# A change to a kernel

A Trainium2 kernel in Tile for eight cores. Each change is traced through the code before it is run; then its result is given, and at the end why.

## The inputs

From the reference program:

~~~python
kernel_name = 'mk_cond_resid_d4_seqx_r4_f61d52'
~~~

The reference program's inputs, by name, type and shape, before any split over the cores:

~~~text
x: bfloat16 [8, 256, 512]
cond_2048: bfloat16 [8, 512]
L0_cond_Wq: bfloat16 [256, 256]
L0_cond_Wk: bfloat16 [256, 256]
L0_cond_Wv: bfloat16 [256, 256]
L0_cond_b: bfloat16 [1]
L1_cond_W_emb: bfloat16 [512, 1024]
L1_cond_b_emb: bfloat16 [1024]
L1_cond_g_norm: bfloat16 [512]
L1_cond_W_qkv: bfloat16 [512, 1536]
L1_cond_g_q: bfloat16 [32]
L1_cond_g_k: bfloat16 [32]
L1_cond_W_out: bfloat16 [512, 512]
L2_cond_W_ih: bfloat16 [512, 1536]
L2_cond_W_hh: bfloat16 [512, 1536]
L2_cond_b_ih: bfloat16 [1536]
L2_cond_b_hh: bfloat16 [1536]
L3_cond_rms_weight: bfloat16 [512]
L3_cond_Wk: bfloat16 [512, 512]
L3_cond_Wo: bfloat16 [512, 512]
L3_cond_ln_gamma: bfloat16 [512]
L3_cond_ln_beta: bfloat16 [512]
~~~

## The kernel

This version passes the check below. Lines that stand in the diff are not repeated here, as marked.

~~~python
# ... lines 1 to 3 stand in the diff
from concourse.masks import make_identity
from concourse.replica_groups import get_cc_xor_peer_info
F32 = mybir.dt.float32
BF = mybir.dt.bfloat16
AF = mybir.ActivationFunctionType
OP = mybir.AluOpType
AX = mybir.AxisListType
# ... lines 11 to 16 stand in the diff
    nc = tc.nc
    PSUM = bass.MemoryType.PSUM
    pid = nc.sync.partition_id()
# ... lines 20 to 31 stand in the diff
        for i, nm in enumerate(("Wk", "Wq", "Wv")):
            t = wp.tile([P, 2, 256], BF, name="n" + nm)
            nc.scalar.dma_start(out=t[:], in_=ins["L0_cond_" + nm][:].rearrange("(a p) c -> p a c", p=P))
            wn[nm] = t
        cond = ins["cond_2048"]
        mask_b = wp.tile([P, 512], BF, name="mask_b")
        nc.sync.dma_start(out=mask_b[:], in_=cond[bass.ds(pid, 1), :].to_broadcast([P, 512]))
        b_row = wp.tile([1, 1], BF, name="b_row")
        nc.scalar.dma_start(out=b_row[:], in_=ins["L0_cond_b"][:].unsqueeze(0))
        cond_col = wp.tile([P, 4], BF, name="cond_col")
        nc.sync.dma_start(out=cond_col[:], in_=cond[bass.ds(pid, 1), :].rearrange("o (k p) -> p (o k)", p=P))
        def col(name, n, key):
            t = wp.tile([P, n], BF, name=name)
            nc.scalar.dma_start(out=t[:], in_=key.rearrange("(k p) -> p k", p=P))
            return t
        def wide(name, key, n, eng):
            t = wp.tile([P, 4, n], BF, name=name)
            eng.dma_start(out=t[:], in_=ins[key][:].rearrange("(k p) n -> p k n", p=P))
            return t
        ident = wp.tile([P, P], BF, name="ident")
        make_identity(nc, ident[:])
        b_emb = col("b_emb", 8, ins["L1_cond_b_emb"][:])
        g_norm = col("g_norm", 4, ins["L1_cond_g_norm"][:])
        gq = wp.tile([P, 1], BF, name="gq")
        gk = wp.tile([P, 1], BF, name="gk")
        W_emb = wide("W_emb", "L1_cond_W_emb", 1024, nc.sync)
        for t, k in ((gq, "L1_cond_g_q"), (gk, "L1_cond_g_k")):
            for j in range(4):
                nc.sync.dma_start(out=t[32 * j:32 * j + 32, :], in_=ins[k][:].unsqueeze(1))
        W_qkv = wide("W_qkv", "L1_cond_W_qkv", 1536, nc.sync)
        Wk3 = wide("Wk3", "L3_cond_Wk", 512, nc.sync)
        Wo3 = wide("Wo3", "L3_cond_Wo", 512, nc.sync)
        W_out = wide("W_out", "L1_cond_W_out", 512, nc.sync)
        bias_full = wp.tile([P, 2048], BF, name="bias_full")
        nc.gpsimd.memset(bias_full[:], 0.0)
        bi_row = wp.tile([1, 1024], BF, name="bi_row")
        nc.sync.dma_start(out=bi_row[:], in_=ins["L2_cond_b_ih"][0:1024].unsqueeze(0))
        nc.sync.dma_start(out=bias_full[0:1, 0:1536], in_=ins["L2_cond_b_hh"][:].unsqueeze(0))
        nc.sync.dma_start(out=bias_full[0:1, 1536:2048], in_=ins["L2_cond_b_ih"][1024:1536].unsqueeze(0))
        W_ih = wide("W_ih", "L2_cond_W_ih", 1536, nc.sync)
        W_hh = wide("W_hh", "L2_cond_W_hh", 1536, nc.sync)
        qcol = wp.tile([P, 4], BF, name="qcol")
        nc.sync.dma_start(out=qcol[:], in_=cond[1, :].rearrange("(k p) -> p k", p=P))
        rmsw = wp.tile([P, 4], BF, name="rmsw")
        nc.sync.dma_start(out=rmsw[:], in_=ins["L3_cond_rms_weight"][:].rearrange("(k p) -> p k", p=P))
        gam = wp.tile([P, 512], BF, name="gam")
        nc.sync.dma_start(out=gam[:], in_=ins["L3_cond_ln_gamma"][:].unsqueeze(0).to_broadcast([P, 512]))
        bet = wp.tile([P, 512], BF, name="bet")
        nc.sync.dma_start(out=bet[:], in_=ins["L3_cond_ln_beta"][:].unsqueeze(0).to_broadcast([P, 512]))
        one_row = wp.tile([P, 512], BF, name="one_row")
        comb = wp.tile([P, 512], BF, name="comb")
        e16 = wp.tile([P, 4, 32], BF, name="e16")
        wT = {}
        for nm in ("Wk", "Wq"):
            wT[nm] = wp.tile([P, 2, 16, 32], BF, name="T" + nm)
        nc.vector.memset(wT["Wk"][:], 0.0)
        nc.gpsimd.memset(wT["Wq"][:], 0.0)
        nc.vector.memset(comb[:], 0.0)
        nc.vector.memset(e16[:], 0.0)
        nc.vector.memset(e16[0:1, :, 16:17], 1.0)
        nc.vector.memset(one_row[:], 0.0)
        nc.vector.memset(one_row[0:1, :], 1.0)
        eps6 = wp.tile([P, 1], F32, name="eps6")
        nc.vector.memset(eps6[:], 1e-6)
        Va = wp.tile([P, 4, 16, 17], BF, name="Va")
        nc.gpsimd.memset(Va[:, :, :, 16:17], 1.0)
        ones_bf = wp.tile([P, P], BF, name="ones_bf")
        nc.gpsimd.memset(ones_bf[:], 1.0)
        ones_f = wp.tile([P, P], F32, name="ones_f")
        nc.gpsimd.memset(ones_f[:], 1.0)
        blk = wp.tile([P, 4], BF, name="blk")
        nc.gpsimd.memset(blk[:], 0.0)
        for j in range(4):
            nc.gpsimd.memset(blk[32 * j:32 * j + 32, j:j + 1], 1.0)
        sel = wp.tile([P, 8, 32], BF, name="sel")
        selg = wp.tile([P, 8, 32], BF, name="selg")
        nc.gpsimd.memset(sel[:], 0.0)
        nc.gpsimd.memset(selg[:], 0.0)
        for m in range(8):
            nc.gpsimd.tensor_scalar_mul(sel[:, m, 4 * m:4 * m + 4], blk[:], 1.0 / 32)
        selT = wp.tile([32, 8, P], BF, name="selT")
        sWr = wp.tile([P, 1536], BF, name="sWr")
        nc.gpsimd.memset(sWr[:], 0.0)
        Va1 = ap.tile([P, 2, 16, 33], BF, name="Va1")
        nc.gpsimd.memset(Va1[:, :, :, 32:33], 1.0)
        every = [ap.tile([P, 7, 512], BF, name="every%d" % a) for a in range(2)]
# ... lines 118 to 124 stand in the diff
        nc.vector.tensor_scalar_mul(b4[:], b_row[:], 4.0)
        t0 = wp.tile([1, 512], F32, name="t0")
        t1 = wp.tile([1, 512], F32, name="t1")
        nc.vector.tensor_scalar(t0[:], mask_b[0:1, :], -1.0, mmax[:], OP.mult, OP.add)
        nc.vector.tensor_scalar(t1[:], mask_b[0:1, :], b4[:], None, OP.mult)
        nc.vector.scalar_tensor_tensor(comb[0:1, :], t0[:], 4.0 * NEG, t1[:], OP.mult, OP.add)
        xm = wp.tile([P, 2, 512], BF, name="xm")
        nc.vector.tensor_tensor(xm[:], x_nat[:], mask_b[:].unsqueeze(1).to_broadcast([P, 2, 512]), OP.mult)
        WvT = wp.tile([P, 2, 256], BF, name="WvT")
        def wtrans(nm):
            tp = bank(BF, 1024, "tp")
            for ct in range(2):
                for ot in range(2):
# ... lines 138 to 151 stand in the diff
                mm(ps[:], e16[:].rearrange("p j d -> p (j d)"), aug[:], False, True)
                (nc.scalar.copy if g == 0 and nm == "Wq" else nc.vector.tensor_copy)(dst[:, g, :], ps[:])
        xT = wp.tile([P, 4, 256], BF, name="xT")
        def vproj(tt):
            ps = bank(name="v")
            for ct in range(2):
                mm(ps[:, 0:256], x_nat[:, ct, tt * 128:(tt + 1) * 128], WvT[:, ct, :], ct == 0, ct == 1)
            nc.vector.tensor_copy(Va[:, tt, :, 0:16], ps[:, 0:256].rearrange("p (h d) -> p h d", d=16))
        def xtrans():
            tp = bank(BF, 1024, "tp")
            for tt in range(4):
                for ct in range(2):
                    nc.tensor.transpose(tp[:, (tt * 2 + ct) * 128:(tt * 2 + ct + 1) * 128],
                                        x_nat[:, ct, tt * 128:(tt + 1) * 128], ident[:])
# ... lines 166 to 485 stand in the diff
                for arm in tc.SwitchCoreId([mybir.EngineType.Pool], n=256):
                    rank = arm.logical % 8
                    if rank:
                        to = get_cc_xor_peer_info(arm.logical, rank, node_id_4=arm.node_id_4)
                        cc.remote_dma(every[a][:, rank - 1, :], outb[a][:], remote_sem=cc.sems[a], pid=to.peer_pid,
                                      routing_id=to.peer_routing_id, dma_engine_mask=to.peer_dma_mask)
                    else:
                        inc = sum(bin(get_cc_xor_peer_info(arm.logical + r, r, node_id_4=arm.node_id_4).peer_dma_mask).count("1")
                                  for r in range(1, 8))
                        cc.wait_inc(cc.sems[a], inc, acquire=[every[a][:]])
        for a in range(2):
            nc.scalar.dma_start(out=outs[0][0, a * 128:(a + 1) * 128, :], in_=outb[a][:])
            nc.sync.dma_start(out=outs[0][1:8, a * 128:(a + 1) * 128, :].rearrange("r p f -> p r f"), in_=every[a][:])
~~~

## The check

Each version is built for the chip and then run in the instruction-level simulator with its race detector on. The run must end, and the outputs must be finite and agree with the reference within bounds. A version can fail by a data race, a semaphore race, a deadlock, NaN or inf, wrong values, a read of memory that it has not written, or a refusal by the build. The simulator fills memory that was never written with NaN and refuses most reads of bytes that still belong to an earlier tile. Tile gives a tile its slot at its first write; tiles of one tag take their slots in the order in which the code first writes them, while other ready work may be reordered; a deadlock over slots is found when the kernel is built.

## Change 1, to the kernel above

~~~diff
--- before.py
+++ after.py
@@ -1,3 +1,4 @@
+from contextlib import ExitStack
 import concourse.bass as bass
 import concourse.tile as tile
 from concourse import mybir
@@ -11,6 +12,7 @@
 P = 128
 NEG = -1e30
 SWEEPS = 6
+ENG = mybir.EngineType
 def input_shard_spec():
     return {"x": (("core_a", "core_b", "hbm"), None, None)}
 def kernel(tc, ins, outs):
@@ -20,12 +22,18 @@
     NOSYNC = mybir.DependencyInfo(mybir.DependencyClass.NoSync, mybir.DependencyReason.DATA)
     def mm(out, lhsT, rhs, start, stop):
         return nc.tensor.matmul(out, lhsT, rhs, start=start, stop=stop, skip_group_check=True)
-    with tc.tile_pool(name="w", bufs=1) as wp, tc.tile_pool(name="act", bufs=1) as ap, \
-            tc.tile_pool(name="ps", bufs=2, space=PSUM) as pp, tc.tile_pool(name="sb", bufs=2) as sp:
+    with ExitStack() as ctx:
+        wp = ctx.enter_context(tc.tile_pool(name="w", bufs=1))
+        ap = ctx.enter_context(tc.tile_pool(name="act", bufs=1))
+        sp = ctx.enter_context(tc.tile_pool(name="sb", bufs=2))
+        pctx = ctx.enter_context(ExitStack())
+        pp = pctx.enter_context(tc.tile_pool(name="ps", bufs=2, space=PSUM))
         def bank(dt=F32, n=512, name="bk"):
             return pp.tile([P, n], dt, tag="a", name=name, bufs=4)
         def bank2(name):
             return pp.tile([P, 2, 512], F32, tag="s", name=name, bufs=2)
+        warm = wp.tile([P, 512], BF, name="warm")
+        nc.vector.memset(warm[:], 0.0)
         x_nat = wp.tile([P, 2, 512], BF, name="x_nat")
         nc.sync.dma_start(out=x_nat[:], in_=ins["x"][0].rearrange("(a p) t -> p a t", p=P))
         wn = {}
@@ -118,7 +126,18 @@
         for a in range(2):
             nc.gpsimd.memset(every[a][:], 0.0)
         outb = [ap.tile([P, 512], BF, name="outb%d" % a) for a in range(2)]
+        rcs = ap.tile([P, 8, 8], F32, name="rcs")
+        rcs1 = ap.tile([P, 4, 8], F32, name="rcs1")
+        zt = [ap.tile([P, 4, 129], F32, name="zt%d" % c) for c in range(2)]
+        ct = [ap.tile([P, 4, 129], BF, name="ct%d" % c) for c in range(2)]
+        for c in range(2):
+            nc.gpsimd.memset(zt[c][:, :, 0:1], 0.0)
+        nc.gpsimd.tensor_copy(ct[0][:, :, 0:1], cond_col[:].unsqueeze(2))
+        ctx.enter_context(tc.manual_schedule(engines={ENG.PE, ENG.Activation, ENG.DVE}))
         nc.scalar.preload_act_table_set("natural_log_exp_and_others")
+        wps = bank(name="warm")
+        for _ in range(8):
+            mm(wps[:], warm[:, 0:128], warm[:], True, True)
         mmax = wp.tile([1, 1], F32, name="mmax")
         nc.vector.tensor_reduce(mmax[:], mask_b[0:1, :], axis=AX.X, op=OP.max)
         b4 = wp.tile([1, 1], F32, name="b4")
@@ -138,14 +157,14 @@
                     nc.tensor.transpose(tp[:, (ct * 2 + ot) * 128:(ct * 2 + ot + 1) * 128],
                                         wn[nm][:, ot, ct * 128:(ct + 1) * 128], ident[:])
             if nm == "Wv":
-                nc.scalar.copy(WvT[:].rearrange("p a o -> p (a o)"), tp[:, 0:512])
+                nc.vector.tensor_copy(WvT[:].rearrange("p a o -> p (a o)"), tp[:, 0:512])
             else:
-                nc.scalar.copy(wT[nm][:, :, :, 0:16].rearrange("p a h d -> p (a h) d"),
+                (nc.scalar.copy if nm == "Wk" else nc.vector.tensor_copy)(wT[nm][:, :, :, 0:16].rearrange("p a h d -> p (a h) d"),
                                tp[:, 0:512].rearrange("p (q d) -> p q d", d=16))
         QT = wp.tile([P, 4, 512], BF, name="QT")
         KT = wp.tile([P, 4, 512], BF, name="KT")
-        def proj(g):
-            for nm, dst, src, aug in (("Wk", KT, xm, comb), ("Wq", QT, x_nat, one_row)):
+        def proj(g, which):
+            for nm, dst, src, aug in ((("Wk", KT, xm, comb), ("Wq", QT, x_nat, one_row))[which],):
                 ps = bank(name="qk")
                 for ct in range(2):
                     mm(ps[:], wT[nm][:, ct, 4 * g:4 * g + 4, :].rearrange("p h d -> p (h d)"), src[:, ct, :], ct == 0, False)
@@ -166,320 +185,407 @@
             nc.vector.tensor_copy(xT[:].rearrange("p a c -> p (a c)"), tp[:])
         x1T = ap.tile([P, 4, 256], BF, name="x1T")
         sq = ap.tile([P, 4, 256], BF, name="sq")
-        def scores(p):
-            pt = sp.tile([P, 4, 2, 512], BF, tag="pt", name="pt", bufs=2)
+        pts0 = {}
+        def scores(n):
+            p, kt = divmod(n, 4)
+            if kt == 0:
+                pts0[p] = sp.tile([P, 4, 2, 512], BF, tag="pt", name="pt", bufs=2)
             g = p // 2
-            for kt in range(4):
-                s = bank2("s")
-                for i in range(2):
-                    j = 2 * (p % 2) + i
-                    mm(s[:, i, :], KT[32 * j:32 * j + 32, g, kt * 128:(kt + 1) * 128], QT[32 * j:32 * j + 32, g, :], True, True)
-                nc.scalar.activation(pt[:, kt, :, :], s[:], AF.Exp, scale=0.25)
-            return pt
-        def av(p, pt):
-            y = bank(name="y")
+            s = bank2("s")
+            for i in range(2):
+                j = 2 * (p % 2) + i
+                mm(s[:, i, :], KT[32 * j:32 * j + 32, g, kt * 128:(kt + 1) * 128], QT[32 * j:32 * j + 32, g, :], True, True)
+            nc.scalar.activation(pts0[p][:, kt, :, :], s[:], AF.Exp, scale=0.25)
+        ys = {}
+        def av(p, i):
+            if i == 0:
+                ys[p] = bank(name="y")
+            y, pt = ys[p], pts0[p]
             yv = y[:, 0:4 * 2 * 17].rearrange("p (q h d) -> p q h d", q=4, h=2)
-            for i in range(2):
-                for qt in range(4):
-                    for kt in range(4):
-                        mm(yv[:, qt, i, :], pt[:, kt, i, qt * 128:(qt + 1) * 128], Va[:, kt, 2 * p + i, :], kt == 0, kt == 3)
-            rc = sp.tile([P, 4, 2, 1], F32, tag="rc", name="rc")
-            nc.vector.reciprocal(rc[:], yv[:, :, :, 16:17])
+            for qt in range(4):
+                for kt in range(4):
+                    mm(yv[:, qt, i, :], pt[:, kt, i, qt * 128:(qt + 1) * 128], Va[:, kt, 2 * p + i, :], kt == 0, kt == 3)
+            if i == 0:
+                return
+            rc = rcs[:, p, :].rearrange("p (q h) -> p q h", q=4).unsqueeze(3)
+            nc.vector.reciprocal(rc, yv[:, :, :, 16:17])
             yn = sp.tile([P, 4, 2, 16], BF, tag="yn", name="yn")
             nc.vector.tensor_tensor(yn[:].rearrange("p q h d -> p (q h) d"), yv[:, :, :, 0:16].rearrange("p q h d -> p (q h) d"),
-                                    rc[:].rearrange("p q h d -> p (q h) d").to_broadcast([P, 8, 16]), OP.mult)
+                                    rcs[:, p, :].unsqueeze(2).to_broadcast([P, 8, 16]), OP.mult)
             c = slice(32 * p, 32 * p + 32)
             nc.vector.tensor_tensor(x1T[:, :, c], xT[:, :, c], yn[:].rearrange("p q h d -> p q (h d)"), OP.add)
             nc.vector.tensor_tensor(sq[:, :, c], x1T[:, :, c], x1T[:, :, c], OP.mult)
         qk_sb = [ap.tile([P, 2, 4, 128], BF, name="qk_sb%d" % h) for h in range(2)]
         qkn = ap.tile([P, 8, 256], BF, name="qkn")
-        def l1_front(hf):
-            c = slice(128 * hf, 128 * hf + 128)
-            ms = bank(name="ms")
+        lnt = [ap.tile([P, 129], F32, name="lnt%d" % h) for h in range(2)]
+        irs = [ap.tile([P, 128], BF, name="irs%d" % h) for h in range(2)]
+        ei = [ap.tile([1, 128], BF, name="ei%d" % h) for h in range(2)]
+        rcol = [ap.tile([P, 1], F32, name="rcol%d" % h) for h in range(2)]
+        eps_row = wp.tile([1, 32], BF, name="eps_row")
+        nc.gpsimd.memset(eps_row[:], 1e-6)
+        hold = {}
+        def half(hf):
+            return slice(128 * hf, 128 * hf + 128)
+        def f_ms(hf):
+            c = half(hf)
+            ms = hold["ms"] = bank(name="ms")
             for tt in range(4):
                 mm(ms[:, 0:128], ones_bf[:], sq[:, tt, c], tt == 0, tt == 3)
             for tt in range(4):
                 mm(ms[:, 128:129], sq[:, tt, c], ones_bf[:, 0:1], tt == 0, tt == 3)
-            lnt = ap.tile([P, 129], F32, name="lnt%d" % hf)
-            nc.scalar.activation(lnt[:], ms[:, 0:129], AF.Ln, scale=1.0 / 512, bias=eps6[:])
-            irs = ap.tile([P, 128], BF, name="irs%d" % hf)
-            nc.scalar.activation(irs[:], lnt[:, 0:128], AF.Exp, scale=0.5)
-            ei = ap.tile([1, 128], BF, name="ei%d" % hf)
-            nc.scalar.activation(ei[:], lnt[0:1, 0:128], AF.Exp)
-            rcol = ap.tile([P, 1], F32, name="rcol%d" % hf)
-            nc.scalar.activation(rcol[:], lnt[:, 128:129], AF.Exp, scale=-0.5)
-            q2 = sp.tile([P, 2, 4, 128], BF, tag="q2", name="q2", bufs=1)
-            for t in range(2):
-                ps = bank(name="qk1")
-                pv = ps[:].rearrange("p (m c) -> p m c", m=4)
-                for m in range(4):
-                    for k in range(4):
-                        mm(pv[:, m, :], W_qkv[:, k, (4 * t + m) * 128:(4 * t + m + 1) * 128], x1T[:, k, c], m == 0 and k == 0, False)
-                for m in range(4):
-                    mm(pv[:, m, :], sWr[:, (4 * t + m) * 128:(4 * t + m + 1) * 128], irs[:], False, m == 3)
+        def f_irs(hf):
+            nc.scalar.activation(lnt[hf][:], hold["ms"][:, 0:129], AF.Ln, scale=1.0 / 512, bias=eps6[:])
+            nc.scalar.activation(irs[hf][:], lnt[hf][:, 0:128], AF.Exp, scale=0.5)
+            nc.scalar.activation(rcol[hf][:], lnt[hf][:, 128:129], AF.Exp, scale=-0.5)
+            nc.scalar.activation(ei[hf][:], lnt[hf][0:1, 0:128], AF.Exp)
+        def f_qk(hf, t):
+            pv = bank(name="qk1")[:].rearrange("p (m c) -> p m c", m=4)
+            hold["qk%d" % t] = pv
+            for m in range(4):
+                for k in range(4):
+                    mm(pv[:, m, :], W_qkv[:, k, (4 * t + m) * 128:(4 * t + m + 1) * 128], x1T[:, k, half(hf)], m == 0 and k == 0, False)
+        def f_aug(hf, t):
+            pv = hold["qk%d" % t]
+            if t == 0:
+                hold["q2"] = sp.tile([P, 2, 4, 128], BF, tag="q2", name="q2", bufs=1)
+            q2 = hold["q2"]
+            for m in range(4):
+                mm(pv[:, m, :], sWr[:, (4 * t + m) * 128:(4 * t + m + 1) * 128], irs[hf][:], False, m == 3)
+            nc.vector.tensor_copy(qk_sb[hf][:, t, :, :], pv)
+            if hf:
                 nc.scalar.activation(q2[:, t, :, :], pv, AF.Square)
-                nc.vector.tensor_copy(qk_sb[hf][:, t, :, :], pv)
+            else:
+                nc.vector.tensor_tensor(q2[:, t, :, :], qk_sb[hf][:, t, :, :], qk_sb[hf][:, t, :, :], OP.mult)
+        def f_v(hf):
             ps = bank(name="v1")
             for k in range(4):
-                mm(ps[:], x1T[:, k, c], W_qkv[:, k, 1024:1536], k == 0, False)
-            mm(ps[:], irs[:], sWr[:, 1024:1536], False, True)
-            nc.vector.tensor_scalar(Va1[:, hf, :, 0:32], ps[:].rearrange("p (h d) -> p h d", d=32), rcol[:], None, OP.mult)
-            ms2 = bank(name="ms2")
+                mm(ps[:], x1T[:, k, half(hf)], W_qkv[:, k, 1024:1536], k == 0, False)
+            mm(ps[:], irs[hf][:], sWr[:, 1024:1536], False, True)
+            nc.vector.tensor_scalar(Va1[:, hf, :, 0:32], ps[:].rearrange("p (h d) -> p h d", d=32), rcol[hf][:], None, OP.mult)
+        def f_ms2(hf):
+            ms2 = hold["ms2"] = bank(name="ms2")
             for m in range(8):
-                mm(ms2[0:32, 0:128], sel[:, m, :], q2[:, m // 4, m % 4, :], m == 0, False)
-            mm(ms2[0:32, 0:128], eps_row[:], ei[:], False, True)
-            ln2 = ap.tile([32, 128], F32, name="ln2_%d" % hf)
-            rst = ap.tile([32, 128], BF, name="rst%d" % hf)
-            nc.scalar.activation(ln2[:], ms2[0:32, 0:128], AF.Ln)
+                mm(ms2[0:32, 0:128], sel[:, m, :], hold["q2"][:, m // 4, m % 4, :], m == 0, False)
+            mm(ms2[0:32, 0:128], eps_row[:], ei[hf][:], False, True)
+        def f_rst(hf):
+            ln2 = sp.tile([32, 128], F32, tag="ln2", name="ln2", bufs=1)
+            rst = hold["rst"] = sp.tile([32, 128], BF, tag="rst", name="rst", bufs=1)
+            nc.scalar.activation(ln2[:], hold["ms2"][0:32, 0:128], AF.Ln)
             nc.scalar.activation(rst[:], ln2[:], AF.Exp, scale=-0.5)
-            for t in range(2):
+        def f_bc(hf):
+            for t in (1, 0):
                 ps = bank(name="bc")
                 for m in range(4):
-                    mm(ps[:, m * 128:(m + 1) * 128], selT[:, 4 * t + m, :], rst[:], True, True)
-                nc.vector.tensor_tensor(qkn[:, 4 * t:4 * t + 4, c], qk_sb[hf][:, t, :, :], ps[:].rearrange("p (m c) -> p m c", m=4), OP.mult)
-        def modulation():
+                    mm(ps[:, m * 128:(m + 1) * 128], selT[:, 4 * t + m, :], hold["rst"][:], True, True)
+                nc.vector.tensor_tensor(qkn[:, 4 * t:4 * t + 4, half(hf)], qk_sb[hf][:, t, :, :],
+                                        ps[:].rearrange("p (m c) -> p m c", m=4), OP.mult)
+        ss = wp.tile([P, 8], F32, name="ss_sb")
+        gs = wp.tile([P, 4], F32, name="gs")
+        sh_bf = wp.tile([P, 4], BF, name="sh_bf")
+        def mod_ss():
             sps = bank(name="ss")
             for m in range(8):
                 for k in range(4):
                     mm(sps[:, m:m + 1], W_emb[:, k, m * 128:(m + 1) * 128], cond_col[:, k:k + 1], k == 0, k == 3)
-            ss = wp.tile([P, 8], F32, name="ss_sb")
             nc.vector.tensor_tensor(ss[:], sps[:, 0:8], b_emb[:], OP.add)
-            gs = wp.tile([P, 4], F32, name="gs")
             nc.vector.scalar_tensor_tensor(gs[:], ss[:, 0:4], 1.0, g_norm[:], OP.add, OP.mult)
-            sh_bf = wp.tile([P, 4], BF, name="sh_bf")
             nc.vector.tensor_copy(sh_bf[:], ss[:, 4:8])
-            for j in range(3):
-                vps = bank(name="swv")
-                for k in range(4):
-                    mm(vps[0:1, :], sh_bf[:, k:k + 1], W_qkv[:, k, 512 * j:512 * j + 512], k == 0, k == 3)
-                nc.vector.tensor_copy(sWr[0:1, 512 * j:512 * j + 512], vps[0:1, :])
+        def mod_sw(j):
+            vps = bank(name="swv")
             for k in range(4):
-                nc.vector.tensor_scalar(W_qkv[:, k, :], W_qkv[:, k, :], gs[:, k:k + 1], None, OP.mult)
-        eps_row = wp.tile([1, 32], BF, name="eps_row")
-        nc.vector.memset(eps_row[:], 1e-6)
-        wq3 = wp.tile([P, 4], F32, name="wq3")
+                mm(vps[0:1, :], sh_bf[:, k:k + 1], W_qkv[:, k, 512 * j:512 * j + 512], k == 0, k == 3)
+            nc.vector.tensor_copy(sWr[0:1, 512 * j:512 * j + 512], vps[0:1, :])
+            for k in range(4):
+                w = W_qkv[:, k, 512 * j:512 * j + 512]
+                nc.vector.tensor_scalar(w, w, gs[:, k:k + 1], None, OP.mult)
         def small_prep():
             gqk = wp.tile([P, 1], F32, name="gqk")
-            nc.vector.scalar_tensor_tensor(gqk[:], gq[:], float(32 ** 0.5), gk[:], OP.mult, OP.mult)
+            nc.gpsimd.tensor_tensor(gqk[:], gq[:], gk[:], OP.mult)
             for m in range(8):
                 if m < 4:
-                    nc.gpsimd.tensor_scalar(selg[:, m, 4 * m:4 * m + 4], blk[:], gqk[:], 1.0 / 32, OP.mult, OP.mult)
+                    nc.gpsimd.tensor_scalar(selg[:, m, 4 * m:4 * m + 4], blk[:], gqk[:], float(32 ** -0.5), OP.mult, OP.mult)
                 else:
                     nc.gpsimd.tensor_copy(selg[:, m, 4 * m:4 * m + 4], blk[:])
+        def small_tr():
             tpb = bank(BF, 1024, "tp")
             for m in range(8):
                 nc.tensor.transpose(tpb[0:32, m * 128:(m + 1) * 128], selg[:, m, :], ident[:])
             nc.vector.tensor_copy(selT[:].rearrange("c m p -> c (m p)"), tpb[0:32, :])
+        wq3 = wp.tile([P, 4], F32, name="wq3")
         def late_prep():
-            nc.vector.tensor_tensor(bias_full[0:1, 0:1024], bias_full[0:1, 0:1024], bi_row[:], OP.add)
-            nc.vector.tensor_tensor(wq3[:], qcol[:], rmsw[:], OP.mult)
+            nc.gpsimd.tensor_tensor(bias_full[0:1, 0:1024], bias_full[0:1, 0:1024], bi_row[:], OP.add)
+            nc.gpsimd.tensor_tensor(wq3[:], qcol[:], rmsw[:], OP.mult)
             for k in range(4):
                 nc.gpsimd.tensor_tensor(W_out[:, k, k * 128:(k + 1) * 128], W_out[:, k, k * 128:(k + 1) * 128], ident[:], OP.add)
         WkT = wp.tile([P, 4, 512], BF, name="WkT")
         WoT = wp.tile([P, 4, 512], BF, name="WoT")
-        def w3trans(src, dst):
-            for h2 in range(2):
-                tp = bank(BF, 1024, "tp")
-                for hh in range(2):
-                    for kt in range(4):
-                        nc.tensor.transpose(tp[:, (hh * 4 + kt) * 128:(hh * 4 + kt + 1) * 128],
-                                            src[:, kt, (2 * h2 + hh) * 128:(2 * h2 + hh + 1) * 128], ident[:])
-                nc.vector.tensor_copy(dst[:, 2 * h2:2 * h2 + 2, :].rearrange("p a k -> p (a k)"), tp[:])
+        def w3trans(src, dst, h2):
+            tp = bank(BF, 1024, "tp")
+            for hh in range(2):
+                for kt in range(4):
+                    nc.tensor.transpose(tp[:, (hh * 4 + kt) * 128:(hh * 4 + kt + 1) * 128],
+                                        src[:, kt, (2 * h2 + hh) * 128:(2 * h2 + hh + 1) * 128], ident[:])
+            nc.scalar.copy(dst[:, 2 * h2:2 * h2 + 2, :].rearrange("p a k -> p (a k)"), tp[:])
+        small_prep()
+        late_prep()
+        fill = {
+            0: [lambda: wtrans("Wv")], 1: [lambda: vproj(0), lambda: vproj(1)], 2: [lambda: vproj(2), lambda: vproj(3)],
+            3: [xtrans],
+            4: [lambda: proj(1, 0)], 5: [lambda: proj(1, 1)], 6: [lambda: av(0, 0)], 7: [lambda: av(0, 1), small_tr],
+            8: [lambda: av(1, 0)], 9: [lambda: av(1, 1)], 10: [lambda: proj(2, 0)], 11: [lambda: proj(2, 1)],
+            12: [lambda: av(2, 0), mod_ss], 13: [lambda: av(2, 1)], 14: [lambda: mod_sw(0)], 15: [lambda: mod_sw(1)],
+            16: [lambda: av(3, 0)], 17: [lambda: av(3, 1)], 18: [lambda: proj(3, 0)], 19: [lambda: proj(3, 1)],
+            20: [lambda: av(4, 0), lambda: f_ms(0)], 21: [lambda: av(4, 1), lambda: f_irs(0)], 22: [lambda: f_qk(0, 0)], 23: [lambda: mod_sw(2)],
+            24: [lambda: av(5, 0), lambda: f_aug(0, 0)], 25: [lambda: av(5, 1)], 26: [lambda: f_qk(0, 1)], 27: [lambda: f_aug(0, 1)],
+            28: [lambda: av(6, 0), lambda: f_ms2(0)], 29: [lambda: av(6, 1), lambda: f_rst(0)], 30: [lambda: f_v(0)], 31: [lambda: f_bc(0)],
+        }
         wtrans("Wk")
         wtrans("Wq")
-        proj(0)
-        wtrans("Wv")
-        prev = None
-        for p in range(8):
-            pt = scores(p)
-            if p == 0:
-                for tt in range(4):
-                    vproj(tt)
-                xtrans()
-                proj(1)
-            if p == 1:
-                proj(2)
-            if prev is not None:
-                av(p - 1, prev)
-            prev = pt
-            if p == 2:
-                proj(3)
-                modulation()
-            if p == 3:
-                small_prep()
-            if p == 4:
-                l1_front(0)
-            if p == 5:
-                w3trans(Wk3, WkT)
-            if p == 6:
-                w3trans(Wo3, WoT)
-                late_prep()
-        av(7, prev)
-        l1_front(1)
+        proj(0, 0)
+        proj(0, 1)
+        scores(0)
+        for n in range(32):
+            if n < 31:
+                scores(n + 1)
+            for f in fill[n]:
+                f()
         oT = ap.tile([P, 4, 256], BF, name="oT")
         x2T = ap.tile([P, 4, 256], BF, name="x2T")
-        def att1(g):
-            pts = sp.tile([P, 2, 2, 2, 256], BF, tag="pt", name="pt1", bufs=2)
-            for hp in range(2):
-                s = bank2("s1")
-                for kt in range(2):
-                    for i in range(2):
-                        j = 2 * hp + i
-                        mm(s[:, i, kt * 256:(kt + 1) * 256], qkn[32 * j:32 * j + 32, 4 + g, kt * 128:(kt + 1) * 128],
-                           qkn[32 * j:32 * j + 32, g, :], True, True)
-                nc.scalar.activation(pts[:, hp, :, :, :].rearrange("p i k q -> p i (k q)"), s[:], AF.Exp)
-            return pts
-        def av1(g, pts, wo):
+        ptk = [sp.tile([P, 16, 256], BF, tag="pt", name="ptk%d" % k, bufs=2) for k in range(2)]
+        def s1(kt, heads, q0, q1):
+            s = bank2("s1")
+            w = q1 - q0
+            h = len(heads) // 2
+            for x in range(h):
+                for i in range(2):
+                    hd = heads[2 * x + i]
+                    g, j = divmod(hd, 4)
+                    mm(s[:, i, x * w:(x + 1) * w], qkn[32 * j:32 * j + 32, 4 + g, kt * 128:(kt + 1) * 128],
+                       qkn[32 * j:32 * j + 32, g, q0:q1], True, True)
+            for i in range(2):
+                pass
+            h0 = heads[0]
+            nc.scalar.activation(ptk[kt][:, h0:h0 + 2 * h, q0:q1].rearrange("p (x i) q -> p i x q", i=2),
+                                 s[:, :, 0:h * w].rearrange("p i (x q) -> p i x q", x=h), AF.Exp)
+        lo, hi = list(range(8)), list(range(8, 16))
+        av(7, 0)
+        s1(0, lo, 0, 128)
+        av(7, 1)
+        s1(0, hi, 0, 128)
+        f_qk(1, 0)
+        f_ms(1)
+        f_irs(1)
+        f_qk(1, 1)
+        f_aug(1, 0)
+        f_aug(1, 1)
+        f_v(1)
+        f_ms2(1)
+        f_rst(1)
+        w3trans(Wk3, WkT, 0)
+        f_bc(1)
+        def av1(g, wo):
             o = bank(name="o")
             ov = o[:, 0:264].rearrange("p (q h d) -> p q h d", q=2, h=4)
-            for hp in range(2):
-                for i in range(2):
-                    for qt in range(2):
-                        for kt in range(2):
-                            mm(ov[:, qt, 2 * hp + i, :], pts[:, hp, i, kt, qt * 128:(qt + 1) * 128],
-                               Va1[:, kt, 4 * g + 2 * hp + i, :], kt == 0, kt == 1)
-            rc = sp.tile([P, 2, 4, 1], F32, tag="rc1", name="rc1")
-            nc.vector.reciprocal(rc[:], ov[:, :, :, 32:33])
+            for h in range(4):
+                for qt in range(2):
+                    for kt in range(2):
+                        mm(ov[:, qt, h, :], ptk[kt][:, 4 * g + h, qt * 128:(qt + 1) * 128], Va1[:, kt, 4 * g + h, :], kt == 0, kt == 1)
+            rc = rcs1[:, g, :]
+            nc.vector.reciprocal(rc.rearrange("p (q h) -> p q h", q=2).unsqueeze(3), ov[:, :, :, 32:33])
             on = sp.tile([P, 2, 4, 32], BF, tag="on", name="on")
             nc.vector.tensor_tensor(on[:].rearrange("p q h d -> p (q h) d"), ov[:, :, :, 0:32].rearrange("p q h d -> p (q h) d"),
-                                    rc[:].rearrange("p q h d -> p (q h) d").to_broadcast([P, 8, 32]), OP.mult)
+                                    rc.unsqueeze(2).to_broadcast([P, 8, 32]), OP.mult)
+            hold["on%d" % g] = on
+        def av1b(g, wo):
+            on = hold["on%d" % g]
             tp = bank(BF, 1024, "otp")
             for qt in range(2):
                 nc.tensor.transpose(tp[:, qt * 128:(qt + 1) * 128], on[:, qt, :, :].rearrange("p h d -> p (h d)"), ident[:])
             nc.vector.tensor_copy(oT[:, g, :], tp[:, 0:256])
+        def av1c(g, wo):
             for m in range(4):
                 mm(wo[m // 2][:, (m % 2) * 256:(m % 2 + 1) * 256], W_out[:, g, m * 128:(m + 1) * 128], oT[:, g, :],
                    g == 0 and m % 2 == 0, g == 3)
-        prev = None
-        wo = None
-        for g in range(4):
-            pts = att1(g)
-            if prev is not None:
-                if wo is None:
-                    wo = [bank(name="wo%d" % i) for i in range(2)]
-                av1(g - 1, prev, wo)
-            prev = pts
-        last_exp = nc.scalar.preload_act_table(AF.Sigmoid)
-        av1(3, prev, wo)
+        s1(0, lo, 128, 256)
+        s1(1, [0, 1, 2, 3], 0, 256)
+        s1(1, [4, 5, 6, 7], 0, 256)
+        wo = [bank(name="wo%d" % i) for i in range(2)]
+        av1(0, wo)
+        s1(0, hi, 128, 256)
+        av1(1, wo)
+        av1b(0, wo)
+        s1(1, [8, 9, 10, 11], 0, 256)
+        av1b(1, wo)
+        av1c(0, wo)
+        s1(1, [12, 13, 14, 15], 0, 256)
+        av1c(1, wo)
+        av1(2, wo)
+        av1b(2, wo)
+        av1(3, wo)
+        av1c(2, wo)
+        av1b(3, wo)
+        av1c(3, wo)
+        nc.scalar.preload_act_table(AF.Sigmoid)
         for i in range(2):
             nc.vector.tensor_tensor(x2T[:, 2 * i:2 * i + 2, :], wo[i][:].rearrange("p (m c) -> p m c", m=2), x1T[:, 2 * i:2 * i + 2, :], OP.add)
-        Hb = [ap.tile([P, 4, 264], BF, name="Hb%d" % i) for i in range(2)]
-        for t in Hb:
-            nc.gpsimd.tensor_copy(t[:, :, 0:1], cond_col[:].unsqueeze(2))
-        h0f = ap.tile([P, 4], F32, name="h0f")
-        nc.gpsimd.tensor_copy(h0f[:], cond_col[:])
-        Dl = ap.tile([P, 4, 256], BF, name="Dl")
-        i_n = ap.tile([P, 4, 256], BF, name="i_n")
+        pctx.close()
+        pg = ctx.enter_context(tc.tile_pool(name="pg", bufs=1, space=PSUM))
         CL = 128
-        R2, Z2 = bank2("R"), bank2("Z")
-        R = [R2[:, c, :].rearrange("p (u t) -> p u t", u=4) for c in range(2)]
-        Z = [Z2[:, c, :].rearrange("p (u t) -> p u t", u=4) for c in range(2)]
-        I = [bank(name="I%d" % c)[:].rearrange("p (u t) -> p u t", u=4) for c in range(2)]
-        N = [bank(name="N%d" % c)[:].rearrange("p (u t) -> p u t", u=4) for c in range(2)]
+        def gbank(name, dt=F32, n=512):
+            return pg.tile([P, n], dt, tag=name[:2], name=name)
+        Hb = [ap.tile([P, 2, 4, 129], BF, name="Hb%d" % i) for i in range(2)]
+        Dl = [ap.tile([P, 4, CL], BF, name="Dl%d" % c) for c in range(2)]
+        i_n = [ap.tile([P, 4, CL], BF, name="i_n%d" % c) for c in range(2)]
+        R, Z, I, N = [[gbank("%s%d" % (nm, c))[:].rearrange("p (u t) -> p u t", u=4) for c in range(2)] for nm in "RZIN"]
         for c in range(2):
-            for T, off, boff in ((R, 0, 0), (N, None, 1024), (I, 1024, 1536), (Z, 512, 512)):
+            for T, boff, last in ((R, 0, False), (N, 1024, True), (I, 1536, False), (Z, 512, False)):
                 for u in range(4):
-                    mm(T[c][:, u, :], bias_full[:, boff + u * 128:boff + (u + 1) * 128], one_row[:, 0:CL], u == 0, off is None)
-        for c in range(2):
-            cs = slice(c * CL, (c + 1) * CL)
+                    mm(T[c][:, u, :], bias_full[:, boff + u * 128:boff + (u + 1) * 128], one_row[:, 0:CL], u == 0, last)
+        br = ap.tile([P, 4, 8], F32, name="br")
+        brx = ap.tile([P, 4, 8], F32, name="brx")
+        x3T = ap.tile([P, 4, 256], BF, name="x3T")
+        tl = {}
+        def gi(c):
             for T, off in ((R, 0), (I, 1024), (Z, 512)):
                 for u in range(4):
                     for k in range(4):
-                        mm(T[c][:, u, :], W_ih[:, k, off + u * 128:off + (u + 1) * 128], x2T[:, k, cs], False, k == 3)
-            nc.vector.tensor_copy(i_n[:, :, cs], I[c])
+                        mm(T[c][:, u, :], W_ih[:, k, off + u * 128:off + (u + 1) * 128], x2T[:, k, c * CL:(c + 1) * CL], False, k == 3)
+        def gh(sw, c):
+            rhs = Hb[0][:, c, :, 0:CL] if sw == 1 else Dl[c]
+            for T, off, ks in ((R, 0, (0, 1)), (N, 1024, (0, 1)), (R, 0, (2, 3)), (N, 1024, (2, 3)), (Z, 512, (0, 1, 2, 3))):
+                for k in ks:
+                    for u in range(4):
+                        mm(T[c][:, u, :], W_hh[:, k, off + u * 128:off + (u + 1) * 128], rhs[:, k, :], False, True)
+        def scan(sw, c, pr):
+            H = Hb[sw % 2]
+            u = slice(2 * pr, 2 * pr + 2)
+            nc.vector.tensor_tensor_scan(H[:, c, u, :].rearrange("p u t -> p (u t)"), zt[c][:, u, :].rearrange("p u t -> p (u t)"),
+                                         ct[c][:, u, :].rearrange("p u t -> p (u t)"), 0.0, OP.mult, OP.add)
+            if c == 0:
+                nc.gpsimd.tensor_copy(ct[1][:, u, 0:1], H[:, 0, u, CL:CL + 1])
+        def delta(sw, c, pr):
+            if 0 < sw < SWEEPS:
+                u = slice(2 * pr, 2 * pr + 2)
+                nc.vector.tensor_tensor(Dl[c][:, u, :], Hb[sw % 2][:, c, u, 0:CL], Hb[(sw + 1) % 2][:, c, u, 0:CL], OP.subtract)
+        last = None
         for sw in range(SWEEPS + 1):
-            H, Ho = Hb[sw % 2], Hb[(sw + 1) % 2]
             for c in range(2):
-                cs = slice(c * CL, (c + 1) * CL)
-                if sw > 0:
-                    rhs = Ho if sw == 1 else Dl
-                    for T, off in ((R, 0), (N, 1024), (Z, 512)):
-                        for k in range(4):
-                            for u in range(4):
-                                mm(T[c][:, u, :], W_hh[:, k, off + u * 128:off + (u + 1) * 128], rhs[:, k, cs], False, True)
+                if sw == 0:
+                    gi(c)
+                else:
+                    gh(sw, c)
                 r = sp.tile([P, 4, CL], BF, tag="r", name="r")
                 nc.scalar.activation(r[:], R[c], AF.Sigmoid)
+                if sw == 0:
+                    nc.scalar.copy(i_n[c][:], I[c])
                 t = sp.tile([P, 4, CL], BF, tag="t", name="t")
                 nc.vector.tensor_tensor(t[:], N[c], r[:], OP.mult)
+                if last:
+                    delta(*last, 0)
                 t2 = sp.tile([P, 4, CL], BF, tag="t2", name="t2")
-                nc.vector.tensor_tensor(t2[:], t[:], i_n[:, :, cs], OP.add)
+                nc.vector.tensor_tensor(t2[:], t[:], i_n[c][:], OP.add)
+                if last:
+                    scan(*last, 1)
+                    delta(*last, 1)
+                zc = sp.tile([P, 4, CL], BF, tag="zc", name="zc")
+                nc.scalar.activation(zc[:], Z[c], AF.Sigmoid, scale=-1.0)
                 n = sp.tile([P, 4, CL], BF, tag="n", name="n")
                 nc.scalar.activation(n[:], t2[:], AF.Tanh)
-                zc = sp.tile([P, 4, CL], BF, tag="zc", name="zc")
-                nc.scalar.activation(zc[:], Z[c], AF.Sigmoid, scale=-1.0)
-                z = sp.tile([P, 4, CL], F32, tag="z", name="z")
-                last_act = nc.scalar.activation(z[:], Z[c], AF.Sigmoid)
-                cc = sp.tile([P, 4, CL], BF, tag="cc", name="cc")
-                nc.vector.tensor_tensor(cc[:], zc[:], n[:], OP.mult)
-                for u in range(4):
-                    nc.vector.tensor_tensor_scan(H[:, u, 1 + c * CL:1 + (c + 1) * CL], z[:, u, :], cc[:, u, :],
-                                                 h0f[:, u:u + 1] if c == 0 else H[:, u, c * CL:c * CL + 1], OP.mult, OP.add)
-                    if u % 2 == 1 and 0 < sw < SWEEPS:
-                        nc.vector.tensor_tensor(Dl[:, u - 1:u + 1, cs], H[:, u - 1:u + 1, cs], Ho[:, u - 1:u + 1, cs], OP.subtract)
+                nc.scalar.activation(zt[c][:, :, 1:], Z[c], AF.Sigmoid)
+                nc.vector.tensor_tensor(ct[c][:, :, 1:], zc[:], n[:], OP.mult)
+                scan(sw, c, 0)
+                last = (sw, c)
+            if sw == 0:
+                nc.vector.tensor_reduce(brx[:], x2T[:].rearrange("p k (b t) -> p k b t", b=8), axis=AX.X, op=OP.add)
+                w3trans2 = ((Wk3, WkT, 1), (Wo3, WoT, 0), (Wo3, WoT, 1))
+                for src, dst, h2 in w3trans2:
+                    tp = gbank("I%d" % (h2 if src is Wo3 else 0), BF, 1024)
+                    for hh in range(2):
+                        for kt in range(4):
+                            nc.tensor.transpose(tp[:, (hh * 4 + kt) * 128:(hh * 4 + kt + 1) * 128],
+                                                src[:, kt, (2 * h2 + hh) * 128:(2 * h2 + hh + 1) * 128], ident[:])
+                    nc.scalar.copy(dst[:, 2 * h2:2 * h2 + 2, :].rearrange("p a k -> p (a k)"), tp[:])
+        nc.scalar.preload_act_table_set("natural_log_exp_and_others")
         H = Hb[SWEEPS % 2]
-        pl = nc.scalar.preload_act_table_set("natural_log_exp_and_others")
-        tc.add_manual_dep(pl.ins, last_act.ins.name, NOSYNC, reason="table after the last sigmoid")
-        x3T = ap.tile([P, 4, 256], BF, name="x3T")
-        br = ap.tile([P, 4, 8], F32, name="br")
         brb = ap.tile([P, 4, 8], BF, name="brb")
         x3b = [ap.tile([P, 512], BF, name="x3b%d" % a) for a in range(2)]
-        st = ap.tile([P, 4, 16], F32, name="st")
-        kp = bank(name="kp")
-        Y2 = bank2("Y")
-        for a in range(2):
-            c = slice(128 * a, 128 * a + 128)
-            b4s = slice(4 * a, 4 * a + 4)
-            nc.vector.tensor_tensor(x3T[:, :, c], x2T[:, :, c], H[:, :, 1 + 128 * a:129 + 128 * a], OP.add)
-            nc.vector.tensor_reduce(br[:, :, b4s], x3T[:, :, c].rearrange("p k (b t) -> p k b t", b=4), axis=AX.X, op=OP.add)
-            nc.scalar.copy(brb[:, :, b4s], br[:, :, b4s])
+        st = ap.tile([P, 2, 2, 4, 4], F32, name="st")
+        red = ap.tile([P, 2, 8], F32, name="red")
+        kp = [gbank("I%dkp" % a) for a in range(2)]
+        sc = [gbank("N%dsc" % a) for a in range(2)]
+        Y = [gbank("R%dY" % a) for a in range(2)]
+        def l3_sum(a, k):
+            nc.vector.tensor_reduce(br[:, k, 4 * a:4 * a + 4], H[:, a, k, 1:].rearrange("p k (b t) -> p k b t", b=4), axis=AX.X, op=OP.add)
+        def l3_brb(a):
+            b = slice(4 * a, 4 * a + 4)
+            nc.vector.tensor_tensor(brb[:, :, b], br[:, :, b], brx[:, :, b], OP.add)
+        def l3_keys(a):
             for m in range(4):
                 for k in range(4):
-                    mm(kp[:, 32 * a + m * 4:32 * a + (m + 1) * 4], WkT[:, k, m * 128:(m + 1) * 128], brb[:, k, b4s], k == 0, k == 3)
-            kv = kp[:, 32 * a:32 * a + 16].rearrange("p (m n) -> p m n", m=4)
-            nc.scalar.activation(st[:, :, b4s], kv, AF.Square)
-            nc.vector.tensor_tensor(st[:, :, 8 + 4 * a:12 + 4 * a], kv, wq3[:].unsqueeze(2).to_broadcast([P, 4, 4]), OP.mult)
+                    mm(kp[a][:, m * 4:(m + 1) * 4], WkT[:, k, m * 128:(m + 1) * 128], brb[:, k, 4 * a:4 * a + 4], k == 0, k == 3)
+            kv = kp[a][:, 0:16].rearrange("p (m n) -> p m n", m=4)
+            nc.scalar.activation(st[:, a, 0, :, :], kv, AF.Square)
+            nc.vector.tensor_tensor(st[:, a, 1, :, :], kv, wq3[:].unsqueeze(2).to_broadcast([P, 4, 4]), OP.mult)
+        def l3_red(a):
+            nc.tensor.matmul(sc[a][:, 0:32], ones_f[:], st[:, a, :, :, :].rearrange("p q m n -> p (q m n)"), start=True, stop=True)
+            nc.vector.tensor_reduce(red[:, :, 4 * a:4 * a + 4], sc[a][:, 0:32].rearrange("p (q m n) -> p q n m", q=2, m=4), axis=AX.X, op=OP.add)
+        def l3_y(a):
             for k in range(4):
-                mm(Y2[:, a, k * 128:(k + 1) * 128], x3T[:, k, c], ident[:], k == 0, False)
-        sc = bank(name="sc")
-        for m in range(4):
-            mm(sc[:, 0:16], ones_f[:], st[:, m, :], m == 0, m == 3)
+                mm(Y[a][:, k * 128:(k + 1) * 128], x3T[:, k, half(a)], ident[:], k == 0, False)
+        l3_sum(0, slice(0, 4))
+        l3_brb(0)
+        nc.gpsimd.tensor_tensor(x3T[:, :, half(0)], x2T[:, :, half(0)], H[:, 0, :, 1:], OP.add)
+        l3_keys(0)
+        scan(SWEEPS, 1, 1)
+        l3_sum(1, slice(0, 2))
+        l3_sum(1, slice(2, 4))
+        l3_red(0)
+        l3_y(0)
+        l3_brb(1)
+        nc.vector.tensor_tensor(x3T[:, :, half(1)], x2T[:, :, half(1)], H[:, 1, :, 1:], OP.add)
+        l3_keys(1)
+        pb = gbank("Z0pb")
+        for k in range(4):
+            mm(pb[0:8, :], brb[:, k, :], WoT[:, k, :], k == 0, k == 3)
+        l3_red(1)
+        l3_y(1)
         l3 = ap.tile([P, 8], F32, name="l3")
         r3 = ap.tile([P, 8], F32, name="r3")
-        nc.scalar.activation(l3[:], sc[:, 0:8], AF.Ln, scale=1.0 / 512, bias=eps6[:])
+        nc.scalar.activation(l3[:], red[:, 0, :], AF.Ln, scale=1.0 / 512, bias=eps6[:])
         nc.scalar.activation(r3[:], l3[:], AF.Exp, scale=-0.5)
+        PB = ap.tile([8, 512], BF, name="PB")
+        nc.scalar.copy(PB[:], pb[0:8, :])
         s3 = ap.tile([P, 8], F32, name="s3")
-        nc.vector.tensor_tensor(s3[:], sc[:, 8:16], r3[:], OP.mult)
+        nc.vector.tensor_tensor(s3[:], red[:, 1, :], r3[:], OP.mult)
         mx = ap.tile([P, 1], F32, name="mx")
         nc.vector.tensor_reduce(mx[:], s3[:], axis=AX.X, op=OP.max, negate=True)
         e3 = ap.tile([P, 8], F32, name="e3")
         es = ap.tile([P, 1], F32, name="es")
         nc.scalar.activation(e3[:], s3[:], AF.Exp, bias=mx[:], accum_out=es[:])
+        nc.vector.tensor_tensor(x3b[0][:], Y[0][:], bet[:], OP.add)
+        e8 = ap.tile([8, 1], F32, name="e8")
+        ed = ap.tile([8, 8], F32, name="ed")
+        nc.vector.tensor_tensor(ed[:], e3[0:8, :], ident[0:8, 0:8], OP.mult)
+        ri = ap.tile([8, 1], F32, name="ri")
+        nc.vector.reciprocal(ri[:], es[0:8, :])
+        nc.vector.tensor_reduce(e8[:], ed[:], axis=AX.X, op=OP.add)
+        e8b = ap.tile([8, P], BF, name="e8b")
+        nc.vector.tensor_scalar(e8b[:], ones_bf[0:8, :], e8[:], ri[:], OP.mult, OP.mult)
+        mv = ap.tile([P, 2, 2], F32, name="mv")
+        lv = ap.tile([P, 2], F32, name="lv")
+        rv = ap.tile([P, 2], F32, name="rv")
+        nc.vector.tensor_tensor(x3b[1][:], Y[1][:], bet[:], OP.add)
         for a in range(2):
-            nc.vector.tensor_tensor(x3b[a][:], Y2[:, a, :], bet[:], OP.add)
-        ri = ap.tile([P, 1], F32, name="ri")
-        nc.vector.reciprocal(ri[:], es[:])
-        am = ap.tile([P, 4, 8], F32, name="am")
-        nc.vector.scalar_tensor_tensor(am[:], br[:], ri[:], e3[:].unsqueeze(1).to_broadcast([P, 4, 8]), OP.mult, OP.mult)
-        at = ap.tile([P, 4], F32, name="at")
-        nc.vector.tensor_reduce(at[:], am[:], axis=AX.X, op=OP.add)
-        atb = ap.tile([P, 4, P], BF, name="atb")
-        nc.vector.tensor_copy(atb[:], at[:].unsqueeze(2).to_broadcast([P, 4, P]))
-        mv = ap.tile([P, 2, 2], F32, name="mv")
+            mm(Y[a][:], e8b[:], PB[:], False, True)
+        u = [sp.tile([P, 512], BF, tag="u", name="u") for a in range(2)]
         for a in range(2):
-            for k in range(4):
-                mm(Y2[:, a, :], atb[:, k, :], WoT[:, k, :], False, k == 3)
             bs = ap.tile([P, 6], F32, name="bs%d" % a)
-            nc.vector.bn_stats(bs[:], Y2[:, a, :])
+            nc.vector.bn_stats(bs[:], Y[a][:])
             nc.vector.bn_aggr(mv[:, a, :], bs[:])
-            lv = ap.tile([P, 1], F32, name="lv%d" % a)
-            rv = ap.tile([P, 1], F32, name="rv%d" % a)
-            nc.scalar.activation(lv[:], mv[:, a, 1:2], AF.Ln, bias=eps6[:])
-            nc.scalar.activation(rv[:], lv[:], AF.Exp, scale=-0.5)
-            u = sp.tile([P, 512], BF, tag="u", name="u")
-            nc.vector.tensor_scalar(u[:], Y2[:, a, :], mv[:, a, 0:1], rv[:], OP.subtract, OP.mult)
-            w = sp.tile([P, 512], BF, tag="w", name="w")
-            nc.vector.tensor_tensor(w[:], u[:], gam[:], OP.mult)
-            nc.vector.tensor_tensor(outb[a][:], w[:], x3b[a][:], OP.add)
+            nc.scalar.activation(lv[:, a:a + 1], mv[:, a, 1:2], AF.Ln, bias=eps6[:])
+            nc.scalar.activation(rv[:, a:a + 1], lv[:, a:a + 1], AF.Exp, scale=-0.5)
+            nc.vector.scalar_tensor_tensor(u[a][:], Y[a][:], mv[:, a, 0:1], gam[:], OP.subtract, OP.mult)
+            nc.vector.scalar_tensor_tensor(outb[a][:], u[a][:], rv[:, a:a + 1], x3b[a][:], OP.mult, OP.add)
         with tc.collective(replica_groups=[list(range(8))], shared_outs=[every[0][:], every[1][:]], sems=2) as cc:
             cc.wait_entry_barrier(synchronizes=[every[0][:], every[1][:]])
             for a in range(2):
~~~

### Trace

1. Hunks in diff order.
   - Header: `ExitStack`, `ENG`; pools `wp`, `ap`, `sp`, and `pp` under `pctx`; a `warm` tile.
   - Prologue: `rcs`, `rcs1`, `zt` (F32, 4x129), `ct` (BF, 4x129), `manual_schedule` over PE, Activation and DVE, and eight warm-up matmuls.
   - `wtrans`/`proj`: some copies move to DVE, and `proj` takes `which`.
   - Layer 0: `scores(n)` and `av(p, i)` are split and interleaved through `fill`; tags `pt`, `s`, `a`.
   - Layer 1 front: split into `f_*`; `mod_ss`/`mod_sw`; `small_prep` and `late_prep` go to Pool.
   - Layer 1 attention: `s1` and `ptk` replace `att1`.
   - GRU: pool `pg` with tags R0..N1, flattened scan, deferred `scan`/`delta`.
   - Layer 3: `kp`, `sc`, `Y`, `pb` in `pg`; `PB` and `e8b` replace `atb`.

2. Warm-up: `nc.vector.memset(warm[:], 0.0)` fills all 512 columns before `mm(wps[:], warm[:, 0:128], warm[:], True, True)`. Nothing reads `wps`, so its slot of tag `a` is freed after the eighth matmul.

3. Do the `fill` trips read written data? Trip 0 issues `scores(1)` and then Wv; `vproj` comes at 1 and 2, `xtrans` at 3. `av(0, 0)` at 6 finds Va, xT and exps 0 to 3 traced. `scores(8)` is issued at n=7 and needs `proj(1, …)` from 4 and 5. `scores(16)` at n=15 needs 10 and 11; `scores(24)` at n=23 needs 18 and 19. All precede their readers.

4. Can tag `pt` (two slots) deadlock? At n=7 `scores(8)` first writes `pts0[2]`, while `pts0[0]` is still read by `av(0, 1)`, which follows in `fill[7]`. ACT's exp 8 therefore waits for the PE matmuls of `av(0, 1)`. PE has scores 8 ahead of those; they need only an `s` slot, freed by exp 6, and the `av` matmuls do not need exp 8. There is no cycle between the per-engine orders. Later cases are ahead of need: `scores(12)` comes at n=11 after `av(1, 1)` at 9, and `scores(28)` at 27 after `av(5, 1)` at 25. `ptk[0]` takes the slot of `pts0[6]`, finished at 29. `ptk[1]` follows `av(7, 1)`.

5. Tag `a` (four banks). At trips 22 to 24 the live tiles are qk0, swv and y5. In the second half y7, qk0, ms and qk1 make four, and y7 is released by DVE work traced earlier, so `v1` can enter. In attention o0, o1 and two otp tiles precede wo0 and wo1, which take the slots of o0 and o1; o2 follows an otp. It fits.

6. W_qkv: `mod_sw(j)` computes the sWr columns before scaling the same 512 columns. Groups 0 and 1 are done at 14 and 15, before `f_qk` at 22 and 26; group 2 at 23 precedes `f_v` at 30. `gqk` drops sqrt(32), and the scale becomes 32^-0.5 = sqrt(32)/32, so the values agree.

7. Layer 1 scores, `s1`. The lines are `mm(s[:, i, x * w:(x + 1) * w], qkn[32 * j:32 * j + 32, 4 + g, …], …)` with `hd = heads[2 * x + i]` and `g, j = divmod(hd, 4)`. First call, `lo`, w=128, h=4:
   - x=0: head 0, j=0, bank i=0; head 1, j=1, bank 1.
   - x=1: head 2, j=2, bank 0; head 3, j=3, bank 1.
   - x=2 and x=3: heads 4 to 7, j 0 to 3 again.

   Shapes fit: 4 times 128 columns fill a 2 KiB bank, and output row `h0+2x+i` matches the head.

8. Which row tiles write bank 0 of one `s`? The operands start at partition 32j with K=32, so bank 0 receives row tile 0 (heads 0 and 4) and row tile 2 (heads 2 and 6). Bank 1 receives row tiles 1 and 3. The removed `att1` took a fresh `bank2("s1")` per `hp` with `j = 2 * hp + i`, so each bank saw one row tile only; `scores` keeps that form, one j per bank per tile.

9. Does anything order head 0's write against head 2's? They are on PE, two instructions apart, with no wait between. The Trainium skill's PSUM page says different row tiles may not access one bank at the same time, that software must synchronise them, and that it measured a collision for two such TensorE writes into one bank and quadrant. Its TensorE page measures 32-row tiles at distinct row groups running concurrently, about 4 ns apart at start. At w=128 a matmul lasts about 53 ns or more, so heads 0 and 2 overlap in bank 0, in all four quadrants because M=128. Tile gives two TensorE instructions queue order only, which does not suffice across row tiles. Disjoint columns do not help. The last call, heads 12 to 15 with w=256, repeats it: j=0 and j=2 in bank 0.

10. Other mixed-K writes into one bank: `f_ms2` ends with K=1 after K=128, and `mm(Y[a][:], e8b[:], PB[:], False, True)` has K=8 after K=128. The K=128 matmul occupies every row group, including the later one's, so the pair is not two disjoint row tiles. `f_bc` uses only row tile 0.

11. GRU. Eight `pg` tags make eight banks after `pctx.close()`. `u == 0` starts each bias group; later columns find clear bits. Sweep 1, c=0 reads `Hb[0]`, whose pair 1 scan was traced in trip (0,1). `gh(2, 1)` reads `Dl[1]` from the `delta(1, 1, …)` calls in trip (2,0). In the final sweep `scan(SWEEPS, 1, 1)` comes before `l3_sum(1, slice(2, 4))`. Column 0 has z=0 and c=h0, so the flattened scan resets at each u; `ct[1]` column 0 is copied by Pool from SBUF. Each holds.

12. Layer 3. `brx` plus `br` gives the sums over x3. `ed` picks the diagonal, and `e8b` times `PB` equals the old `atb` product. `u` scaled by `rv` in the second operation is the same algebra. The I0 and I1 banks are reused only after the `i_n` copies. No fault appears.

13. Weighing: order, slots and values hold on the printed lines. The one fault is in `s1`, where row tiles 0 and 2 share bank 0, and 1 and 3 share bank 1, with nothing to separate their writes. It arises on every call, so a reported PSUM bank conflict is the expected first failure; the remaining doubt is whether the detector tracks row tiles.

Verdict before the run: it fails with a data race (chance of passing: 27 in 100).

### Result

The version failed with a data race.

~~~text
concourse.bass_interp.WorkerRaceCondition: Worker process crashed during simulation: 1 (exit code 1), 2 (exit code 1), 3 (exit code 1), 4 (exit code 1), 5 (exit code 1), 6 (exit code 1), 7 (exit code 1), 8 (exit code 1)
Worker 1 raised bass_rust.PsumBankConflict: PSUM bank conflict (core 0): PE WRITE(s1_969) and the earlier PE WRITE(s1_969) both use PSUM bank 4, partitions 0-31, and nothing orders them: the earlier instruction is PE instruction #974 and engine PE is only synchronized with PE instructions through #940. PSUM collision: two Tensor Engine matmuls from different row tiles (stationary operands at SBUF partitions 0 and 64, tiling mode 32x128) write the same PSUM bank quadrant (partitions 0-127 and 0-127) without ordering. The PE array runs different row tiles of one tiling mode concurrently; on trn2 [cut]
Prior Instruction I-970 :  PE Matmult wait:S[DVE_88]>=82 out=[dt.float32@s1_969_set:[[1024, 128], [1, 128]]] in=[dt.bfloat16@qkn_260_set:[[2048, 32], [1, 128]], dt.bfloat16@qkn_260_set+1024:[[2048, 32], [1, 128]]] start_tensor_calc=True stop_tensor_calc=True tile_size=(32, 128) tile_position=(0, 0) ldweights=False  layer=timed_kernel
Current Instruction I-972 :  PE Matmult out=[dt.float32@s1_969_set+128:[[1024, 128], [1, 128]]] in=[dt.bfloat16@qkn_260_set+131072:[[2048, 32], [1, 128]], dt.bfloat16@qkn_260_set+132096:[[2048, 32], [1, 128]]] start_tensor_calc=True stop_tensor_calc=True tile_size=(32, 128) tile_position=(64, 0) ldweights=False  layer=timed_kernel
Prior Instruction Traceback:
File "kernel.py", line 372, in kernel
s1(0, lo, 0, 128)
File "kernel.py", line 363, in s1
mm(s[:, i, x * w:(x + 1) * w], qkn[32 * j:32 * j + 32, 4 + g, kt * 128:(kt + 1) * 128],
File "kernel.py", line 24, in mm
return nc.tensor.matmul(out, lhsT, rhs, start=start, stop=stop, 
~~~

## Trying a fix

Steps 8 and 9 found it: `s1_969` in PSUM bank 4 takes PE #974, tile position (0, 0), then I-972 at (64, 0), heads 0 and 2 of `s1(0, lo, 0, 128)`; PE is synchronized only through #940. Each bank of one `s` needs a single row tile.

~~~diff
--- before.py
+++ after.py
@@ -365,8 +365,9 @@
             for i in range(2):
                 pass
-            h0 = heads[0]
-            nc.scalar.activation(ptk[kt][:, h0:h0 + 2 * h, q0:q1].rearrange("p (x i) q -> p i x q", i=2),
+            g0, j0 = divmod(heads[0], 4)
+            pv4 = ptk[kt][:].rearrange("p (g r) q -> p g r q", r=4)
+            nc.scalar.activation(pv4[:, g0:g0 + h, j0:j0 + 2, q0:q1].rearrange("p g i q -> p i g q"),
                                  s[:, :, 0:h * w].rearrange("p i (x q) -> p i x q", x=h), AF.Exp)
-        lo, hi = list(range(8)), list(range(8, 16))
+        lo, hi = [[4 * g + 2 * hp + i for g in range(4) for i in range(2)] for hp in range(2)]
         av(7, 0)
         s1(0, lo, 0, 128)
@@ -408,15 +409,15 @@
                    g == 0 and m % 2 == 0, g == 3)
         s1(0, lo, 128, 256)
-        s1(1, [0, 1, 2, 3], 0, 256)
-        s1(1, [4, 5, 6, 7], 0, 256)
+        s1(1, [0, 1, 4, 5], 0, 256)
+        s1(1, [2, 3, 6, 7], 0, 256)
         wo = [bank(name="wo%d" % i) for i in range(2)]
+        s1(0, hi, 128, 256)
         av1(0, wo)
-        s1(0, hi, 128, 256)
         av1(1, wo)
         av1b(0, wo)
-        s1(1, [8, 9, 10, 11], 0, 256)
+        s1(1, [8, 9, 12, 13], 0, 256)
         av1b(1, wo)
         av1c(0, wo)
-        s1(1, [12, 13, 14, 15], 0, 256)
+        s1(1, [10, 11, 14, 15], 0, 256)
         av1c(1, wo)
         av1(2, wo)
~~~

Every call now has j in {0, 1} or {2, 3}, so bank `i` sees one row tile, and the next user of the slot waits for the exp. Tile count and columns per call stay. `lo` and `hi` now both touch every group, so `s1(0, hi, 128, 256)` precedes `av1(0, wo)`; the other calls still precede their readers. The strided `ptk` view is the new risk, along with a fault in the GRU or layer 3 hidden so far. Passing is likelier than not. Chance of passing: 77 in 100.

The patched version passed the check.

The run confirms the regrouping and the strided `ptk` view in the simulator; the patched version was not run on a chip. It cures the fault: each bank of one `s` receives a single row tile, and no wait was added for it. A single row tile per bank is this patch's way and not a need: two row tiles may write one bank if something orders the writes. It gives up one interleaving: `s1(0, hi, 128, 256)` no longer stands between `av1(0, wo)` and `av1(1, wo)`, because heads 2 and 3 of group 0 now come with it.

## Why change 1 failed

The rule is in the Trainium skill's PSUM page: different row tiles must not write one bank at the same time, and software has to order them. Before the change, `att1` took a new `bank2("s1")` per `hp`, which left one row tile in each bank. A chip would be harmed: the page measured error 1004 for such writes from four fp32 columns up, and these have 128 or 256.

The trace in hindsight. The forecast before the first run was right on the kind of failure, and step 9 decided it, resting on steps 7 and 8; all three hold. Step 13's doubt "whether the detector tracks row tiles" is settled: it does. The mixed-K writes of step 10 and the order and slot questions of steps 3 to 6, 11 and 12 stand in the patched version, apart from the regrouped heads and the one moved call, so the build and the simulator accept them; none was run on a chip. The run showed no second fault behind the first.

To carry over. When a change regroups matmuls that use only part of the array's rows into shared PSUM banks, list for each bank and quadrant the start partition of every stationary operand: writes there from two different row tiles of one tiling mode need an ordering that the TensorE queue does not give.
